# A change to a kernel

A Trainium2 kernel in raw Bass. Each change is traced through the code before it is run; then its result is given, and at the end why.

## The inputs

From the reference program:

~~~python
kernel_name = 'mk_gnn_ffn_d2_gnn_r8_30ad30'
~~~

The reference program's inputs, by name, type and shape:

~~~text
x: float32 [6250, 256]
src: int32 [100000]
dst: int32 [100000]
L0_gnn_W: float32 [256, 256]
L0_gnn_a_l: float32 [1, 4, 64]
L0_gnn_a_r: float32 [1, 4, 64]
L0_ffn_Wr: float32 [256, 8]
L0_ffn_br: float32 [8]
L0_ffn_W1: float32 [8, 256, 512]
L0_ffn_b1: float32 [8, 512]
L0_ffn_W2: float32 [8, 512, 256]
L0_ffn_b2: float32 [8, 256]
L0_ffn_gamma: float32 [256]
L0_ffn_beta: float32 [256]
L1_gnn_W1: float32 [512, 256]
L1_gnn_g1: float32 [512]
L1_gnn_b1: float32 [512]
L1_gnn_W2: float32 [256, 512]
L1_gnn_g2: float32 [256]
L1_gnn_b2: float32 [256]
L1_ffn_gate_w: float32 [256, 8]
L1_ffn_gate_b: float32 [8]
L1_ffn_w1: float32 [8, 256, 1024]
L1_ffn_b1: float32 [8, 1024]
L1_ffn_w2: float32 [8, 1024, 256]
L1_ffn_b2: float32 [8, 256]
~~~

## The kernel

This version passes the check below. Parts that the changes do not touch are left out, as marked.

~~~python
from contextlib import ExitStack
import concourse.bass as bass
from concourse import mybir
ALU = mybir.AluOpType
ACT = mybir.ActivationFunctionType
AX = mybir.AxisListType
F32 = mybir.dt.float32
F16 = mybir.dt.float16
BF16 = mybir.dt.bfloat16
I32 = mybir.dt.int32
P = 128
N = 6250
D = 256
TILES = 49
# ... lines 15 to 19 left out
EP, EC = P, 782
SHORT = E - (EP - 1) * EC
PADDED = EC - SHORT
ET = 880
PAIR_BITS = 8
PAIR = 1 << PAIR_BITS
PAIRS = ET // 2
TD = 832
HALF = ET // 2
QUAD = 4
QUADS = 4
RING = QUADS * QUAD
DONE = 16 * QUAD
# ... lines 33 to 37 left out
FIRST = EC // BATCH - LATER
# ... lines 39 to 43 left out
OCTS = ET // OCT
# ... lines 45 to 48 left out
CODES = 16
KEYS = 12 + CODES
LOCALS = (ET + P - 1) // P
LAST_LOCAL = ET - (LOCALS - 1) * P
# ... lines 53 to 59 left out
assert 0 < SHORT <= EC and (E + TILES * (PAIR - 1)) // PAIR <= PAIRS and ET % RING == 0
# ... lines 61 to 70 left out
def setup(nc, c, ctx):
    sb = lambda name, shape, dt: ctx.enter_context(nc.sbuf_tensor(name, shape, dt))
    c.iota = sb("iota", [P, ET], F32)
    c.iota16 = sb("iota16", [P, ET], F16)
# ... lines 75 to 80 left out
    c.zeros = sb("zeros", [P, EC], F32)
    c.zeros16 = sb("zeros16", [P, HALF], F16)
# ... lines 83 to 85 left out
    with nc.Block() as block:
        @block.gpsimd
        def _(pool):
            nc.gpsimd.iota(c.iota[:, :], [[1, ET]], base=0, channel_multiplier=0,
                           allow_small_or_imprecise_dtypes=True).then_inc(made, 1)
            nc.gpsimd.iota(c.iota16[:, :], [[1, ET]], base=0, channel_multiplier=0,
# ... lines 92 to 99 left out
        def _(dve):
            dve.wait_ge(made, 7)
            dve.tensor_scalar(c.ident[:, :], c.iota[:, 0:P], c.pidx[:, 0:1], None, ALU.is_equal)
            dve.tensor_scalar(c.ident16[:, :], c.iota[:, 0:P], c.pidx[:, 0:1], None, ALU.is_equal)
# ... lines 104 to 125 left out
                body(t - lag, (t - lag) % u, (t - lag) // u)
def stepped(eng, stages, total, u):
    whole = total // u * u
    for t in range(u):
        for lag, body in stages:
            if t >= lag:
                body(t - lag, (t - lag) % u, (t - lag) // u)
    with eng.Fori(1, total // u) as i:
        for k in range(u):
            for lag, body in stages:
                body(i * u + (k - lag), (k - lag) % u, i - 1 if k < lag else i)
    for t in range(whole, total + max(lag for lag, _ in stages)):
        for lag, body in stages:
            if t - lag < total:
                body(t - lag, (t - lag) % u, (t - lag) // u)
def sort_edges(nc, c, x, src, dst):
    c.phase = "sort"
    sem = lambda name: nc_sem(nc, c, name)
    trio = c.trio
    place_ready, onehot, paid, spread, placed, unpacked = (
        sem(s) for s in "place_ready onehot paid spread placed unpacked".split())
    cleared, emptied_table, positioned, copied, passed, padded, beyond = (
# ... lines 148 to 154 stand in the diff
        {t: sem(f"{s}_{t}") for t in ("dst", "src")}
        for s in ("split totalled summed based ended table masked scanned picked usedhit "
                  "pos_whole").split())
    tailed, offset, diagonal, shifted = (
# ... lines 159 to 165 stand in the diff
        sb = lambda name, shape, dt: ctx.enter_context(nc.sbuf_tensor(f"sort_{name}", shape, dt))
        ps = lambda name, shape: ctx.enter_context(nc.psum_tensor(f"sort_{name}", shape, F32))
        keys = {t: sb(f"key_{t}", [EP, EC], I32) for t in ("src", "dst")}
        others = {t: sb(f"oth_{t}", [EP, EC], I32) for t in ("src", "dst")}
        tmp_i = sb("tmp_i", [EP, EC], I32)
        pay1, pay2 = sb("pay1", [EP, EC], F32), sb("pay2", [EP, EC], F32)
        hi16 = {t: sb(f"hi16_{t}", [EP, EC], F16) for t in ("src", "dst")}
        both16 = {t: sb(f"both16_{t}", [EP, EC], F16) for t in ("src", "dst")}
        shift = {t: sb(f"shift_{t}", [EP, EC], I32) for t in ("src", "dst")}
        masks = sb("masks", [EP, 2 * BOTH, EC], F16)
        tail, tail_i = sb("tail", [EP, BOTH], F32), sb("tail_i", [EP, BOTH, 2], I32)
        off_i, off_parts = sb("off_i", [EP, 2, 2 * BOTH], I32), sb("off_parts", [EP, 2 * BOTH, 2], F32)
        diag = sb("diag", [EP, 4, 2, EP], F16)
# ... lines 179 to 185 stand in the diff
        nt, inc = (sb(n, [P, TILES], F32) for n in ("nt", "inc"))
        off = sb("off", [P, 2 * BOTH], F32)
        col_i, col_f, endc = sb("col_i", [TILES, 2], I32), sb("col_f", [TILES, 1], F32), sb("endc", [TILES, 1], F32)
# ... lines 189 to 195 stand in the diff
        codes = room[:, 0:ET * CODES].bitcast(BF16).rearrange("p (t f) -> p t f", f=CODES)
# ... lines 197 to 202 stand in the diff
        ps_pos = ps("pos", [P, 2, 512])
        block = ctx.enter_context(nc.Block())
        halves = lambda t: t.rearrange("p (a b) -> p a b", a=2)
        @block.sync
        def _(sp):
            sp.wait_ge(padded, 4)
            for t, (key, other) in (("dst", (dst, src)), ("src", (src, dst))):
                for to, of in ((keys[t], key), (others[t], other)):
                    sp.dma_start(to[0:EP - 1, :], of[0:(EP - 1) * EC].rearrange("(p c) -> p c", p=EP - 1)
                                 ).then_inc(loaded[t], 16)
                    sp.dma_start(to[EP - 1:EP, 0:SHORT], of[(EP - 1) * EC:E].rearrange("(p c) -> p c", p=1)
                                 ).then_inc(loaded[t], 16)
            sp.dma_start(c.x0[0:N, :], x[:, :]).then_inc(filled, 16)
            sp.dma_start(c.x0[N:NP, :], c.zeros[0:PADS, 0:D]).then_inc(filled, 16)
            sp.dma_start(c.slots_in[0:X1 * SLOTS, :].rearrange("(p r) d -> p r d", p=P),
                         c.zeros[:, 0:D].unsqueeze(1).broadcast_to([P, X1 * SLOTS // P, D])).then_inc(filled, 16)
            sp.wait_ge(cleared, 1)
            sp.dma_start(c.slots_dst[0:P * TD, :].rearrange("(p t) w -> p t w", p=P), back[:, :, :]
                         ).then_inc(emptied_table, 16)
            sp.wait_ge(evicted, 1)
            sp.dma_start(c.codes[:, :], codes[:, :, :].rearrange("p t f -> p (t f)")).then_inc(local_stored, 16)
            sp.wait_ge(evicted, 4)
            sp.dma_start(c.locals[0:(LOCALS - 1) * P, :].rearrange("(k t) p -> t k p", t=P),
                         local[:, 0:(LOCALS - 1) * P].rearrange("t (k p) -> t k p", p=P)).then_inc(local_stored, 16)
            sp.dma_start(c.locals[(LOCALS - 1) * P:ET, :], local[0:LAST_LOCAL, (LOCALS - 1) * P:LOCALS * P]
                         ).then_inc(local_stored, 16)
            sp.wait_ge(local_stored, 48)
            sp.wait_ge(filled, 48)
        @block.gpsimd
        def _(pool):
            for t in ("dst", "src"):
                pool.memset(keys[t][:, SHORT:EC], NP + P).then_inc(padded, 1)
                pool.memset(others[t][:, SHORT:EC], 0).then_inc(padded, 1)
# ... lines 236 to 253 left out
                    batch(i, s)
            for s in range(FIRST % 4):
                pool.wait_ge(sent[s], (FIRST // 4) * (16 * B))
                batch(FIRST // 4, s)
            for s in range(4):
                pool.wait_ge(sent[s], 16 * B * (FIRST // 4 + (s < FIRST % 4)))
        bits = {"dst": 7, "src": PAIR_BITS}
        runs = {"dst": TD, "src": PAIRS}
        ranks = {"dst": ps_pos, "src": accs[0]}
        steps = {"dst": [0], "src": [0]}
        def stepper(t):
            n = steps[t]
            def step(ins):
                ins.then_inc(split[t], 1)
                n[0] += 1
                dve_of[0].wait_ge(split[t], n[0])
            return step
        dve_of = [None]
        def dve_keys(dve, t):
            step = stepper(t)
            key, oth = keys[t], others[t]
            dve.wait_ge(loaded[t], 64)
# ... lines 276 to 289 stand in the diff
                step(dve.tensor_copy(plo[:, :], key[:, :]))
                step(dve.tensor_scalar(tmp_i[:, :], oth[:, :], 7, None, ALU.bitwise_and))
                step(dve.tensor_scalar(oth[:, :], oth[:, :], 3, None, ALU.arith_shift_right))
                step(dve.tensor_copy(pay2[:, :], oth[:, :]))
                step(dve.tensor_scalar(ptile[:, :], plo[:, :], 8.0, 8.0, ALU.mult, ALU.add))
                step(dve.tensor_tensor(pay1[:, :], ptile[:, :], tmp_i[:, :], ALU.add))
        def dve_rank(dve, t, first, last):
            def marks(q):
                if t == "src":
                    dve.wait_ge(shifted["dst"], 4 * q + 12)
                for b, one in ((2 * q, ONE), (2 * q + 1, SECOND)):
                    dve.tensor_scalar(masks[:, bass.ds(b, 1), :].rearrange("p a c -> p (a c)"), hi16[t][:, :],
                                      c.iota[0:EP, bass.ds(b, 1)], float(one), ALU.is_equal, ALU.mult
                                      ).then_inc(masked[t], 1)
            def both(q, k, more):
                dve.wait_ge(masked[t], 2 * q + 2)
                dve.wait_ge(tailed[t], q + 1)
                dve.wait_ge(picked[t], q + 1)
                dve.tensor_tensor_scan(cum[:, k, :], masks[:, bass.ds(2 * q, 1), :].rearrange("p a c -> p (a c)"),
                                       masks[:, bass.ds(2 * q + 1, 1), :].rearrange("p a c -> p (a c)"), 0.0,
                                       ALU.add, ALU.add).then_inc(scanned[t], 1)
                if more:
                    marks(q + 1)
                dve.wait_ge(scanned[t], q + 1)
                dve.tensor_copy(tail[:, bass.ds(q, 1)], cum[:, k, EC - 1:EC]).then_inc(tailed[t], 1)
                dve.wait_ge(usedhit[t], q + 1)
                dve.scalar_tensor_tensor(out=hit[:, k, :], in0=both16[t][:, :], scalar=c.iota[0:EP, bass.ds(q, 1)],
                                         in1=cum[:, k, :], op0=ALU.is_equal, op1=ALU.mult).then_inc(picked[t], 1)
# ... lines 318 to 326 left out
        def dve_offsets(dve, t, bucket_of):
            step = stepper(t)
            whole, many = float(1 << bits[t]), runs[t]
# ... lines 330 to 356 left out
            dve.tensor_scalar(ge[:, 0:many], c.iota[0:TILES, 0:many], endc[:, 0:1], None, ALU.is_ge).then_inc(based[t], 1)
            dve.wait_ge(table[t], 1)
            if t == "dst":
                step(dve.tensor_copy(bucket_of[0:1, :].rearrange("p (a b) -> p a b", a=2), accs[0][0:1, :, 0:many // 2]))
# ... lines 361 to 364 left out
        def dve_positions(dve, t):
            step = stepper(t)
            key, oth = keys[t], others[t]
            dve.wait_ge(pos_whole[t], 1)
            step(dve.tensor_copy(halves(tmp_i[:, :]), ranks[t][0:EP, :, 0:HC]))
            step(dve.tensor_scalar(key[:, :], tmp_i[:, :], 2, 1023, ALU.arith_shift_right, ALU.bitwise_and))
            step(dve.tensor_scalar(tmp_i[:, :], tmp_i[:, :], 12, None, ALU.arith_shift_right))
            step(dve.tensor_tensor(tmp_i[:, :], tmp_i[:, :], key[:, :], ALU.subtract))
            step(dve.tensor_tensor(tmp_i[:, :], tmp_i[:, :], shift[t][:, :], ALU.mult))
            step(dve.tensor_tensor(key[:, :], key[:, :], tmp_i[:, :], ALU.add))
            dve.wait_ge(shifted[t], 2 * TILES + 10)
            step(dve.tensor_tensor(halves(tmp_i[:, :]), halves(key[:, :]), accs[1][0:EP, :, 0:HC], ALU.add))
            step(dve.tensor_scalar(key[:, :], tmp_i[:, :], 127, None, ALU.bitwise_and))
            lo, at = (plo, ptile) if t == "src" else (turn_lo, turn_at)
            step(dve.tensor_copy(lo[:, :], key[:, :]))
            step(dve.tensor_scalar(key[:, :], tmp_i[:, :], 7, None, ALU.arith_shift_right))
            step(dve.tensor_copy(at[:, :], key[:, :]))
# ... lines 382 to 385 left out
        @block.vector
        def _(dve):
            dve.memset(out_of[:, :], 0.0).then_inc(beyond, 1)
            dve.tensor_scalar(edge[:, :], c.pidx[:, :], float(EP - 1), None, ALU.is_equal).then_inc(beyond, 1)
            dve.wait_ge(beyond, 2)
            dve.tensor_scalar(out_of[:, HC - PADDED:HC], c.iota[:, 0:PADDED], float(P), float(ET * P + P - 1), ALU.mult,
                              ALU.add).then_inc(beyond, 1)
            dve.wait_ge(beyond, 3)
            dve.tensor_scalar(out_of[:, :], out_of[:, :], edge[:, 0:1], None, ALU.mult).then_inc(beyond, 1)
            dve_of[0] = dve
            dve.memset(off[:, :], 0.0).then_inc(beyond, 1)
            dve.wait_ge(beyond, 5)
            dve_keys(dve, "dst")
            dve_rank(dve, "dst", 0, BOTH - 1)
            dve_offsets(dve, "dst", c.buc_d)
            dve_keys(dve, "src")
            dve_rank(dve, "src", 0, MIDDLE)
            dve_positions(dve, "dst")
            dve_rank(dve, "src", MIDDLE, BOTH - 1)
            dve_offsets(dve, "src", c.buc_s)
            dve_positions(dve, "src")
            def factors(t, k, turn):
# ... lines 408 to 417 stand in the diff
                ins.then_inc(unpacked, 1)
                n[0] += 1
                dve.wait_ge(unpacked, n[0])
            dve.wait_ge(placed, 1)
            step(dve.tensor_copy(halves(u1[:, :]), accs[0][:, :, 0:HALF]))
            step(dve.tensor_scalar(u2[:, :], u1[:, :], 3, None, ALU.arith_shift_right))
            step(dve.tensor_scalar(c.loc_s[:, :], u2[:, :], -1.0, None, ALU.add))
            step(dve.tensor_scalar(u2[:, :], u1[:, :], 7, None, ALU.bitwise_and))
            step(dve.tensor_scalar(halves(u3[:, :]), accs[1][:, :, 0:HALF], -8.0, float(ZROW), ALU.mult, ALU.add))
            step(dve.tensor_tensor(c.idx_s[:, 0:ET], u3[:, :], u2[:, :], ALU.subtract))
            step(dve.tensor_copy(c.deg[:, :], psd[:, 0:TILES]))
            dve.sem_inc(local_ready, 1)
            fields = ((0, 4, 5, 3), (4, 4, 3, 3), (8, 8, 0, 7))
            step(dve.tensor_scalar(u2[:, :], u1[:, :], 3, None, ALU.arith_shift_right))
            step(dve.tensor_scalar(u2[:, :], u2[:, :], -1.0, None, ALU.add))
            for at, many, shift, low in fields:
                step(dve.tensor_scalar(u3[:, :], u2[:, :], shift, low, ALU.arith_shift_right, ALU.bitwise_and))
                step(dve.tensor_copy(field[:, :], u3[:, :]))
                step(dve.tensor_tensor(codes[:, :, at:at + many], field[:, :].unsqueeze(2).broadcast_to([P, ET, many]),
                                       c.iota[:, 0:many].unsqueeze(1).broadcast_to([P, ET, many]), ALU.is_equal))
            dve.sem_inc(evicted, 1)
            dve.wait_ge(turned, 1)
# ... lines 440 to 444 left out
            step(dve.tensor_scalar(c.idx_s[:, ET:ET + RING], u2[:, 0:RING], 0.0, None, ALU.mult))
        @block.scalar
        def _(act):
# ... lines 448 to 459 left out
            def pay(t, k, turn):
                act.wait_ge(place_ready, t + 1)
                act.wait_ge(spread, t + 1)
# ... lines 463 to 465 left out
            stepped(act, [(0, pay)], EC, U)
# ... lines 467 to 517 left out
        def _(pe):
# ... lines 519 to 532 left out
                for q in range(2):
                    for k in range(4):
                        add_offset(pe, "dst", 8 * i + 4 * q + k, k)
                    add_rank(pe, "src", 2 * i + q, q)
            add_offset(pe, "dst", TILES - 1, 0)
            whole_offsets(pe, "dst")
            with pe.Fori(TILES // 8, BOTH // 2) as i:
                add_rank(pe, "src", 2 * i, 0)
                add_rank(pe, "src", 2 * i + 1, 1)
            add_rank(pe, "src", BOTH - 1, 0)
            whole_ranks(pe, "src")
            totals(pe, "src")
            empty_offsets(pe, "src")
            with pe.Fori(0, TILES // 4) as i:
                for k in range(4):
                    add_offset(pe, "src", 4 * i + k, k)
            add_offset(pe, "src", TILES - 1, 0)
            whole_offsets(pe, "src")
            pe.sem_inc(spread, U)
            pe.wait_ge(onehot, 1)
            for acc in accs:
                for a in range(2):
# ... lines 555 to 560 stand in the diff
                    for a in range(2):
                        pe.matmul(acc[:, a, 0:HALF], l12[:, k, m, :], hot[:, k, a * HALF:(a + 1) * HALF],
                                  start=False, stop=False)
                pe.matmul(psd[:, 0:TILES], dlo[:, k, :], dhi[:, k, :], start=False, stop=False
                          ).then_inc(spread, 1)
            stepped(pe, [(0, place)], EC, U)
            for acc in accs:
                for a in range(2):
                    pe.matmul(acc[:, a, 0:HALF], c.zeros16[:, 0:P], c.zeros16[:, :], start=False, stop=True)
            pe.matmul(psd[:, 0:TILES], c.zeros16[:, 0:P], c.zeros16[:, 0:TILES], start=False,
                      stop=True).then_inc(placed, 1)
            pe.wait_ge(local_ready, 1)
            for k in range(LOCALS):
                n = min(P, ET - k * P)
                at = (k % 4) * P
                last = pe.transpose(ps_pos[0:n, k // 4, at:at + P], c.loc_s[:, k * P:k * P + n], c.ident[:, :])
            last.then_inc(turned, 1)
def normalise(dve, sem, rooted, g, x, out, st, mean, rstd, var, done=0):
    tmp = var
    n = [0]
    def step(ins):
        ins.then_inc(sem, 1)
        n[0] += 1
        dve.wait_ge(sem, done + n[0])
# ... lines 585 to 602 left out
def root(pool, c, sem, rooted, passed, g, rstd, var, done=0):
# ... lines 604 to 609 left out
def attention_tables(dve, c, wide, col, whole, five, tabled):
    n = [0]
    def step(ins):
        ins.then_inc(tabled, 1)
        n[0] += 1
        dve.wait_ge(tabled, n[0])
# ... lines 616 to 619 left out
    step(dve.tensor_tensor(c.other[:, :, 1:5, :], five[:, :, 1:5].unsqueeze(3).broadcast_to([P, OCTS, 4, 5]),
                           five[:, :, :].unsqueeze(2).broadcast_to([P, OCTS, 4, 5]), ALU.not_equal))
# ... lines 622 to 624 left out
    step(dve.tensor_scalar(c.owner[:, :, 1:5], five[0:TILES, :, 1:5], c.pidx[0:TILES, 0:1], None, ALU.is_equal))
    step(dve.tensor_copy(c.owner[:, :, 0], c.owner[:, :, 1]))
    step(dve.tensor_copy(whole[:, 0, :], c.iota[:, 0:P]))
    for k, (at, many, shift, low) in enumerate(((12, 4, 5, 3), (16, 4, 3, 3), (20, 8, 0, 7))):
        step(dve.tensor_scalar(whole[:, 1, :], whole[:, 0, :], shift, low, ALU.arith_shift_right, ALU.bitwise_and))
        step(dve.tensor_copy(wide[:, k, :], whole[:, 1, :]))
        step(dve.tensor_scalar(col[:, 0:1], c.pidx[:, :], -float(at), None, ALU.add))
        step(dve.tensor_scalar(col[:, 1:2], col[:, 0:1], 0.0, FAR, ALU.is_ge, ALU.mult))
        step(dve.tensor_scalar(col[:, 2:3], col[:, 0:1], float(many), None, ALU.is_lt))
        step(dve.tensor_tensor(col[:, 1:2], col[:, 1:2], col[:, 2:3], ALU.mult))
        step(dve.tensor_scalar(wide[:, k, :], wide[:, k, :], col[:, 0:1], col[:, 1:2], ALU.not_equal, ALU.mult))
    step(dve.tensor_tensor(wide[:, 3, :], wide[:, 0, :], wide[:, 1, :], ALU.add))
    step(dve.tensor_tensor(wide[:, 4, :], wide[:, 3, :], wide[:, 2, :], ALU.add))
# ... lines 638 to 641 left out
    for h in range(HEADS):
        step(dve.tensor_scalar(col[:, 5:6], col[:, 3:4], float(h), None, ALU.is_equal))
        step(dve.tensor_tensor(col[:, 6:7], col[:, 5:6], col[:, 4:5], ALU.mult))
        step(dve.tensor_scalar(c.sel[:, h, :], wide[:, 4, :], col[:, 6:7], None, ALU.add))
def project_heads(nc, c, W, a_l, a_r):
    c.phase = "heads"
    sem = lambda name: nc_sem(nc, c, name)
    wloaded, rooted, lnstep, normed, turned, xt_made, projected, evac, passed, pieced, cut, tabled = (
        sem(s) for s in "wloaded rooted lnstep normed turned xt_made projected evac passed pieced cut tabled".split())
    xin, stored = [sem("xin0"), sem("xin1")], [sem("stored0"), sem("stored1")]
    with ExitStack() as ctx:
        sb = lambda name, shape, dt: ctx.enter_context(nc.sbuf_tensor(f"heads_{name}", shape, dt))
# ... lines 654 to 662 left out
        wide, col = sb("wide", [P, 5, P], F32), sb("col", [P, 16], F32)
# ... lines 664 to 667 left out
        def _(sp):
            sp.dma_start(w[:, :, 0:D], W.rearrange("(k p) d -> p k d", p=P)).then_inc(wloaded, 16)
            for j, a in enumerate((a_l, a_r)):
                sp.dma_start(al[:, j, :], a.rearrange("a h d -> a (h d)").broadcast_to([P, D])).then_inc(wloaded, 16)
# ... lines 672 to 679 left out
        def _(dve):
            n = [0]
            def step(ins):
                ins.then_inc(lnstep, 1)
                n[0] += 1
                dve.wait_ge(lnstep, n[0])
            dve.sem_inc(normed, 2)
            attention_tables(dve, c, wide, col, whole, five, tabled)
# ... lines 688 to 695 left out
            def pieces(g, s):
# ... lines 697 to 699 left out
                if isinstance(g, int) and g == GROUPS - 1:
                    last = own[:, UNROLL - 1, :]
                    dve.tensor_scalar(bad[:, 0, :], c.valid[:, 0:1].broadcast_to([P, HEADS]), -FAR, FAR, ALU.mult, ALU.add
# ... lines 703 to 777 left out
def gather_rows(pool, few, table, ring, gathered, freed, copied, passed, total=ET):
    with pool.Fori(0, total // RING) as i:
        for h in range(QUADS):
            pool.wait_ge(copied, QUADS * i + h + 1)
            pool.wait_ge(freed, (QUADS * i + h) * QUAD + QUAD)
            pool.sem_inc(passed, 1)
            for k in range(QUAD):
                pool.indirect_dma_start(out=ring[:, QUAD * h + k, :], out_offset=None, in_=table[:, :],
                                        in_offset=bass.IndirectOffsetOnAxis(ap=few[:, h, k:k + 1], axis=0)
                                        ).then_inc(gathered[h], 16)
def first_indices(nc, idx, few, copied):
    for k in range(QUADS):
        nc.scalar.copy(few[:, k, :], idx[:, QUAD * k:QUAD * k + QUAD]).then_inc(copied, 1)
def next_indices(nc, act, idx, few, gathered, copied, q, k, turn_):
    act.wait_ge(gathered[k], DONE * turn_ + DONE)
    nc.scalar.copy(few[:, k, :], idx[:, bass.ds(q * QUAD + RING, QUAD)]).then_inc(copied, 1)
def one_hots(dve, c, local, oh, q, k, compare):
    return dve.tensor_tensor(oh[:, QUAD * k:QUAD * k + QUAD, :], c.iota[:, 0:P].unsqueeze(1).broadcast_to([P, QUAD, P]),
                             local[:, bass.ds(q * QUAD, QUAD)].unsqueeze(2).broadcast_to([P, QUAD, P]), compare)
def attend(nc, c):
    c.phase = "attend"
    W = HD + 1
    sem = lambda name: nc_sem(nc, c, name)
    (copied, passed, turned, evicted, spread, reduced, chain, chained, scaled, located, looked, scoring, scored,
     exped, weighed, oh_made, scattered, added, fallen, rescaled, tables, tabled) = (
        sem(s) for s in ("copied passed turned evicted spread reduced chain chained scaled located looked "
# ... lines 804 to 808 left out
    with ExitStack() as ctx:
        sb = lambda name, shape, dt: ctx.enter_context(nc.sbuf_tensor(f"attend_{name}", shape, dt))
# ... lines 811 to 813 left out
        line = sb("line", [P, 2, OCT * P], F16)
# ... lines 815 to 826 left out
        ps_key = ps("key", [P, OCT * P], BF16)
# ... lines 828 to 832 left out
        def _(sp):
            sp.sem_inc(located, 2)
            def codes(o, k, turn):
                sp.wait_ge(turned, o + 1)
                with nc.allow_non_contiguous_dma("sixteen numbers beside each row"):
                    sp.dma_start(row[:, slots(k), TW:RW].bitcast(BF16),
                                 c.codes[:, bass.ds(o * (OCT * CODES), OCT * CODES)].rearrange("p (t f) -> p t f", f=CODES)
                                 ).then_inc(coded[k], 16)
            def lines(o, k, turn):
                sp.wait_ge(located, o + 1)
                sp.dma_start(line[:, k % 2, :], c.locals[bass.ds(o * OCT, OCT), :].rearrange("(a t) p -> a (t p)", a=1)
                             .broadcast_to([P, OCT * P])).then_inc(lined[k % 2], 16)
            stepped(sp, [(0, codes), (1, lines)], OCTS, ROWS)
        @block.gpsimd
        def _(pool):
            pool.memset(keys[:, :, :], 0.0).then_inc(emptied, 1)
            def fetch(o, k, turn):
                pool.wait_ge(copied, o + 1)
                for h in range(2):
                    pool.wait_ge(weighed, o * OCT + QUAD * h + QUAD)
                    pool.sem_inc(passed, 1)
                    for m in range(QUAD * h, QUAD * h + QUAD):
# ... lines 855 to 859 left out
        def _(pe):
            pe.sem_inc(spread, 2 * ODD)
# ... lines 862 to 876 left out
            def turn_keys(o, k, turn):
                pe.wait_ge(coded[k], 16 * turn + 16)
                pe.wait_ge(evicted, o + 1)
                for h in range(2):
                    pe.wait_ge(gathered[2 * k + h], DONE * turn + DONE)
                    for m in range(QUAD * h, QUAD * h + QUAD):
# ... lines 883 to 885 left out
            def spread_pair(o, k, j):
# ... lines 887 to 891 left out
                last.then_inc(spread, 1)
            def spread_first(o, k, turn):
                pe.wait_ge(evicted, o + 2)
                spread_pair(o, k, 0)
            def look(o, k, turn):
# ... lines 897 to 911 left out
            def scatter_first(o, k, turn):
                pe.wait_ge(oh_made, o + 1)
                scatter_pair(o, k, 0)
            pair = lambda body, j: lambda o, k, turn: body(o, k, j)
# ... lines 916 to 919 left out
        def _(act):
# ... lines 921 to 926 left out
            def evict(o, k, turn):
                act.wait_ge(turned, o + 1 + ROWS)
                act.wait_ge(spread, o * ODD + ODD)
                nc.scalar.copy(keys[0:KEYS, k % 2, :], ps_key[0:KEYS, :]).then_inc(evicted, 1)
                if not isinstance(o, int) or o + ROWS < OCTS:
                    nc.scalar.copy(few[:, k, :], c.idx_s[:, bass.ds((o + ROWS) * OCT, OCT)]
                                   ).then_inc(copied, 1)
            def exponentials(o, k, turn):
# ... lines 935 to 938 left out
            def weigh(lo, hi):
                def body(o, k, turn):
# ... lines 941 to 947 left out
            def falls(o, k, turn):
# ... lines 949 to 952 left out
        def _(dve):
# ... lines 954 to 968 left out
            def reduce_pair(o, k, j):
                dve.wait_ge(spread, o * ODD + j + 2 * ODD + 1)
# ... lines 971 to 973 left out
            def follow(o, k, turn):
                dve.wait_ge(reduced, o * ODD + ODD + 2)
                dve.tensor_tensor(cand[:, :, :, :], pmax[:, k % 2].unsqueeze(2).broadcast_to([P, HEADS, 5, 5]),
                                  c.other[:, bass.ds(o, 1), :, :].broadcast_to([P, HEADS, 5, 5]), ALU.add
# ... lines 978 to 992 left out
            def locate(o, k, turn):
                dve.wait_ge(lined[k % 2], 32 * turn + 16 * (k // 2) + 16)
                dve.wait_ge(looked, o + 1)
                dve.tensor_scalar(oht[:, k % 2, :], line[:, k % 2, :], c.pidx[:, 0:1], None, ALU.is_equal
                                  ).then_inc(located, 1)
            def hots(o, k, turn):
                dve.wait_ge(scattered, o * ODD + ODD)
                dve.tensor_tensor(oh[:, OCT * (k % 2):OCT * (k % 2) + OCT, :],
                                  c.iota[:, 0:P].unsqueeze(1).broadcast_to([P, OCT, P]),
                                  c.loc_s[:, bass.ds(o * OCT, OCT)].unsqueeze(2).broadcast_to([P, OCT, P]), ALU.is_equal
                                  ).then_inc(oh_made, 1)
            def score(o, k, turn):
# ... lines 1005 to 1018 left out
            def find_first(o, k, turn):
                find(o, 0)
            def find_rest(o, k, turn):
                for j in range(1, ODD):
                    find(o, j)
            def rescale(o, k, turn):
# ... lines 1025 to 1027 left out
                dve.tensor_tensor(at, at, fall[:, k, 1, :].unsqueeze(2).broadcast_to([P, HEADS, W]), ALU.mult
# ... lines 1029 to 1036 left out
            pair = lambda body, j: lambda o, k, turn: body(o, k, j)
# ... lines 1038 to 1042 left out
def close_attention(nc, c):
    c.phase = "close"
    W = D + 4
    sem = lambda name: nc_sem(nc, c, name)
    rooted, lnstep, summed, normed, used, passed, counted, allsummed = (
        sem(s) for s in "rooted lnstep summed normed used passed counted allsummed".split())
    xin, stored = [sem("xin0"), sem("xin1")], [sem("stored0"), sem("stored1")]
    with ExitStack() as ctx:
        sb = lambda name, shape, dt: ctx.enter_context(nc.sbuf_tensor(f"close_{name}", shape, dt))
# ... lines 1052 to 1066 left out
        def _(dve):
            dve.sem_inc(summed, 2)
            def body(g, s, j):
# ... lines 1070 to 1075 left out
                dve.tensor_tensor(att, att, den[:, :, :].unsqueeze(3).broadcast_to([P, UNROLL, HEADS, HD]), ALU.mult
# ... lines 1077 to 1117 left out
def choose_experts(nc, c, Wr, br):
    c.phase = "choose"
    sem = lambda name: nc_sem(nc, c, name)
    loaded, step, given, expd = (sem(s) for s in "loaded step given expd".split())
    with ExitStack() as ctx:
        sb = lambda name, shape, dt: ctx.enter_context(nc.sbuf_tensor(f"choose_{name}", shape, dt))
# ... lines 1124 to 1130 left out
        def _(sp):
            sp.dma_start(wr[:, :, :], Wr.rearrange("(k p) e -> p k e", p=P)).then_inc(loaded, 16)
            sp.dma_start(brow[:, :], br.rearrange("(a e) -> a e", a=1).broadcast_to([P, X0])).then_inc(loaded, 16)
# ... lines 1134 to 1149 left out
        def _(dve):
# ... lines 1151 to 1173 left out
            for m in range(2):
# ... lines 1175 to 1178 left out
                do(dve.tensor_scalar(eq[:, :], c.iota[:, 0:X0], one[:, 4 + m:5 + m], 4.0, ALU.is_equal, ALU.mult))
# ... lines 1180 to 1187 left out
def experts0(nc, c, W1, b1, W2, b2, gamma, beta):
# ... lines 1189 to 1191 left out
    sem = lambda name: nc_sem(nc, c, name)
    (wloaded, wready, rooted, lnstep, turned, xt_made, hidden, gelued, mixed, emptied, passed, step, out, copied) = (
        sem(s) for s in ("wloaded wready rooted lnstep turned xt_made hidden gelued mixed emptied passed step "
                         "out copied").split())
    xin, stored = [sem("xin0"), sem("xin1")], [sem("stored0"), sem("stored1")]
    sent = [sem(f"sent{k}") for k in range(2)]
    with ExitStack() as ctx:
        sb = lambda name, shape, dt: ctx.enter_context(nc.sbuf_tensor(f"experts0_{name}", shape, dt))
# ... lines 1200 to 1215 left out
        def _(sp):
            for m in range(2):
# ... lines 1218 to 1220 left out
                with nc.allow_non_contiguous_dma("a bias, one element to a partition"):
                    sp.dma_start(b1s[:, m, :], b1[bass.ds(e, 1)].rearrange("a (k p) -> p (a k)", p=P)
                                 ).then_inc(wloaded, 16)
                sp.dma_start(b2s[:, m, :], b2[bass.ds(e, 1)].broadcast_to([P, D])).then_inc(wloaded, 16)
            for t, d in ((gam, gamma), (bet, beta)):
                sp.dma_start(t[:, :], d.rearrange("(a e) -> a e", a=1).broadcast_to([P, D])).then_inc(wloaded, 16)
# ... lines 1227 to 1311 left out
        def _(dve):
# ... lines 1313 to 1326 left out
            bias = b2s[:, 0:1, :].broadcast_to([P, UNROLL, D])
            wide = lambda t: t[:, :].unsqueeze(1).broadcast_to([P, UNROLL, D])
            def body(g, s, j):
# ... lines 1330 to 1340 left out
                dve.tensor_tensor(yo[:, s], yo[:, s], wide(gam), ALU.mult).then_inc(step, 1)
                dve.wait_ge(step, at + UNROLL + 2)
                dve.tensor_tensor(yo[:, s], yo[:, s], wide(bet), ALU.add).then_inc(step, 1)
# ... lines 1344 to 1348 left out
def prepare_conv(nc, c):
    c.phase = "prep"
    sem = lambda name: nc_sem(nc, c, name)
    rooted, lnstep, normed, passed, step, powd, returned, unpacked = (
        sem(s) for s in "rooted lnstep normed passed step powd returned unpacked".split())
    xin, stored = [sem("xin0"), sem("xin1")], [sem("stored0"), sem("stored1")]
    with ExitStack() as ctx:
        sb = lambda name, shape, dt: ctx.enter_context(nc.sbuf_tensor(f"prep_{name}", shape, dt))
# ... lines 1357 to 1385 left out
        def _(dve):
# ... lines 1387 to 1393 left out
            def body(g, s, j):
# ... lines 1395 to 1397 left out
                dis = c.dis[:, bass.ds(g * UNROLL, UNROLL)].unsqueeze(2).broadcast_to([P, UNROLL, D])
# ... lines 1399 to 1411 left out
def aggregate(nc, c, tag, table):
    c.phase = tag
    sem = lambda name: nc_sem(nc, c, name)
    copied, passed, oh_made, scattered, added = (sem(s) for s in "copied passed oh_made scattered added".split())
    gathered = [sem(f"gathered{k}") for k in range(QUADS)]
    with ExitStack() as ctx:
        few = ctx.enter_context(nc.sbuf_tensor(f"{tag}_few", [P, QUADS, QUAD], I32))
        sent = ctx.enter_context(nc.sbuf_tensor(f"{tag}_sent", [P, RING, D], F32))
        oh = ctx.enter_context(nc.sbuf_tensor(f"{tag}_oh", [P, RING, P], F32))
        ps_sum = ctx.enter_context(nc.psum_tensor(f"{tag}_sum", [P, 2 * QUAD, 512], F32))
# ... lines 1422 to 1426 left out
        def _(act):
            first_indices(nc, c.idx_d, few, copied)
            indices = lambda q, k, turn_: next_indices(nc, act, c.idx_d, few, gathered, copied, q, k, turn_)
            skewed(act, [(0, indices)], TD // QUAD, QUADS)
        @block.tensor
        def _(pe):
            pe.sem_inc(scattered, RING)
            def scatter(q, k, turn_):
                pe.wait_ge(oh_made, q + 1)
                pe.wait_ge(gathered[k], DONE * turn_ + DONE)
                for m in range(QUAD):
                    pe.wait_ge(added, q * QUAD + m + 1)
                    pe.matmul(ps_sum[:, QUAD * (k % 2) + m, 0:D], oh[:, QUAD * k + m, :], sent[:, QUAD * k + m, :],
                              start=True, stop=True).then_inc(scattered, 1)
            skewed(pe, [(0, scatter)], TD // QUAD, QUADS)
        @block.vector
        def _(dve):
            dve.sem_inc(added, 8)
            def hots(q, k, turn_):
                dve.wait_ge(scattered, q * QUAD + QUAD)
                one_hots(dve, c, c.loc_d, oh, q, k, ALU.is_equal).then_inc(oh_made, 1)
            def add(q, k, turn_):
                for m in range(QUAD):
                    tile = q * QUAD + m
# ... lines 1451 to 1454 left out
                    dve.tensor_tensor(here, here, ps_sum[:, QUAD * (k % 2) + m, 0:D], ALU.add).then_inc(added, 1)
            skewed(dve, [(0, hots), (1, add)], TD // QUAD, QUADS)
            dve.wait_ge(added, TD + 8)
def conv_hidden(nc, c, W1t, g1, b1, W2t):
# ... lines 1459 to 1463 left out
    sem = lambda name: nc_sem(nc, c, name)
    (wloaded, scaled, turned, xt_made, hidden, statted, kept, passed, step, rooted, relued, sent, emptied, out) = (
        sem(s) for s in ("wloaded scaled turned xt_made hidden statted kept passed step rooted relued sent emptied "
                         "out").split())
    stored = [sem("stored0"), sem("stored1")]
    with ExitStack() as ctx:
        sb = lambda name, shape, dt: ctx.enter_context(nc.sbuf_tensor(f"conv_{name}", shape, dt))
# ... lines 1471 to 1481 left out
        with nc.Block() as block:
            @block.sync
            def _(sp):
                sp.dma_start(w1[:, :, :], W1t.rearrange("(k p) f -> p k f", p=P)).then_inc(wloaded, 16)
                sp.dma_start(w2[:, :, :], W2t.rearrange("(k p) f -> p k f", p=P)).then_inc(wloaded, 16)
                with nc.allow_non_contiguous_dma("norm weights, one element to a partition"):
# ... lines 1488 to 1491 left out
            def _(dve):
                dve.sem_inc(turned, 14)
                def body(g, s, j):
                    acc = c.acc[:, bass.ds(g * (UNROLL * D), UNROLL * D)].rearrange("p (k d) -> p k d", d=D)
                    dis = c.dis[:, bass.ds(g * UNROLL, UNROLL)].unsqueeze(2).broadcast_to([P, UNROLL, D])
                    dve.wait_ge(turned, g * UNROLL + 14)
                    dve.tensor_tensor(ag[:, :, :], acc, dis, ALU.mult).then_inc(scaled, 1)
                    for m in range(2 * FC):
                        f, half = m // 2, m % 2
                        n = LAST if isinstance(g, int) and half else NH
# ... lines 1502 to 1615 left out
def close_conv(nc, c, g2, b2, gate_w, gate_b):
    c.phase = "closeconv"
    sem = lambda name: nc_sem(nc, c, name)
# ... lines 1619 to 1622 left out
    with ExitStack() as ctx:
        sb = lambda name, shape, dt: ctx.enter_context(nc.sbuf_tensor(f"closeconv_{name}", shape, dt))
# ... lines 1625 to 1631 left out
        with nc.Block() as block:
            @block.sync
            def _(sp):
                for t, d in ((gam, g2), (bet, b2), (gb, gate_b)):
                    sp.dma_start(t[:, :], d.rearrange("(a e) -> a e", a=1).broadcast_to([P, d.shape[0]])
# ... lines 1637 to 1640 left out
            def _(pe):
# ... lines 1642 to 1652 left out
                def add_squares(g, s, j):
                    pe.wait_ge(squared, g + 1)
                    for k in range(UNROLL):
                        real = vones if isinstance(g, int) and k == UNROLL - 1 else c.ones
# ... lines 1657 to 1667 left out
            def _(dve):
# ... lines 1669 to 1675 left out
                def scale(g, s, j):
                    dis = c.dis[:, bass.ds(g * UNROLL, UNROLL)].unsqueeze(2).broadcast_to([P, UNROLL, D])
# ... lines 1678 to 1682 left out
                wide = mean[:, :].unsqueeze(1).broadcast_to([P, UNROLL, D])
                def square(g, s, j):
                    dve.wait_ge(used, g + 1)
                    dve.tensor_tensor(view(g), view(g), wide, ALU.subtract).then_inc(done2, 1)
# ... lines 1687 to 1693 left out
                twice = c.ident[:, :].unsqueeze(1).broadcast_to([P, 2, P])
# ... lines 1695 to 1697 left out
                dve.tensor_tensor(halved(rstd), vcol[:, 2:4].unsqueeze(2).broadcast_to([P, 2, P]), twice, ALU.mult
# ... lines 1699 to 1720 left out
        def _(dve):
            dve.sem_inc(normed, 2)
            view = lambda g: c.acc[:, bass.ds(g * (UNROLL * D), UNROLL * D)].rearrange("p (k d) -> p k d", d=D)
            wide = lambda t: t[:, :].unsqueeze(1).broadcast_to([P, UNROLL, D])
            def body(g, s, j):
# ... lines 1726 to 1732 left out
                do(dve.tensor_tensor(x3[:, s], view(g), wide(gam), ALU.mult), 1)
                do(dve.tensor_tensor(x3[:, s], x3[:, s], wide(bet), ALU.add), 2)
# ... lines 1735 to 1741 left out
                dve.tensor_tensor(c.logit[:, bass.ds(g * (UNROLL * X1), UNROLL * X1)].rearrange("p (k e) -> p k e", e=X1),
                                  psg[:, s, 0:UNROLL * X1].rearrange("p (k e) -> p k e", e=X1),
                                  gb[:, :].unsqueeze(1).broadcast_to([P, UNROLL, X1]), ALU.add).then_inc(taken, 1)
# ... lines 1745 to 1783 left out
def route(nc, c):
    c.phase = "route"
    sem = lambda name: nc_sem(nc, c, name)
    step, given, peed = (sem(s) for s in "step given peed".split())
    T8 = TILES * X1
    with ExitStack() as ctx:
        sb = lambda name, shape, dt: ctx.enter_context(nc.sbuf_tensor(f"route_{name}", shape, dt))
        p, e, oh, inc, tot, before, tmp = (sb(n, [P, T8], F32) for n in "p e oh inc tot before tmp".split())
        mx, sm, pm, idx, pos, kept, to, node = (sb(n, [P, TILES], F32) for n in "mx sm pm idx pos kept to node".split())
# ... lines 1793 to 1796 left out
        w8 = lambda t: t[:, :].unsqueeze(2).broadcast_to([P, TILES, X1])
# ... lines 1798 to 1811 left out
        def _(dve):
# ... lines 1813 to 1826 left out
            eight = c.iota[:, 0:X1].unsqueeze(1).broadcast_to([P, TILES, X1])
# ... lines 1828 to 1830 left out
            do(dve.tensor_tensor(te(oh), w8(idx), eight, ALU.is_equal))
# ... lines 1832 to 1852 left out
            do(dve.tensor_tensor(to[:, :], pos[:, :], node[:, :], ALU.subtract))
            do(dve.tensor_tensor(to[:, :], to[:, :], kept[:, :], ALU.mult))
            do(dve.tensor_tensor(c.put[:, :], to[:, :], node[:, :], ALU.add))
def dispatch(nc, c):
    c.phase = "dispatch"
    sem = lambda name: nc_sem(nc, c, name)
    copied, passed, free = (sem(s) for s in "copied passed free".split())
    xin, sent = [sem("xin0"), sem("xin1")], [sem("sent0"), sem("sent1")]
    with ExitStack() as ctx:
        sb = lambda name, shape, dt: ctx.enter_context(nc.sbuf_tensor(f"dispatch_{name}", shape, dt))
# ... lines 1863 to 1872 left out
        def _(pool):
            pool.sem_inc(free, 2)
            def send(g, s, turn, before):
                pool.wait_ge(xin[s], 16 * turn + 16)
# ... lines 1877 to 1893 left out
def experts1(nc, c, w1, b1, w2, b2):
# ... lines 1895 to 1898 left out
    sem = lambda name: nc_sem(nc, c, name)
    (turned, xt_made, hidden, relued, mixed, emptied, wfree, yfree, passed) = (
        sem(s) for s in "turned xt_made hidden relued mixed emptied wfree yfree passed".split())
    loaded, stored = [sem("loaded0"), sem("loaded1")], [sem("stored0"), sem("stored1")]
    with ExitStack() as ctx:
        sb = lambda name, shape, dt: ctx.enter_context(nc.sbuf_tensor(f"experts1_{name}", shape, dt))
# ... lines 1905 to 1918 left out
        def _(sp):
            def load(e, s, j):
# ... lines 1921 to 1926 left out
                with nc.allow_non_contiguous_dma("a bias, one element to a partition"):
                    sp.dma_start(b1s[:, s, :], b1[one].rearrange("a (k p) -> p (a k)", p=P)).then_inc(loaded[s], 16)
                sp.dma_start(b2s[:, s, :], b2[one].broadcast_to([P, D])).then_inc(loaded[s], 16)
# ... lines 1930 to 2005 left out
def combine(nc, c, out):
    c.phase = "combine"
    BIG = 3.4028234663852886e38
    sem = lambda name: nc_sem(nc, c, name)
    copied, passed, summed, step, gated = (sem(s) for s in "copied passed summed step gated".split())
    xin, got, stored = ([sem(f"{n}0"), sem(f"{n}1")] for n in ("xin", "got", "stored"))
    with ExitStack() as ctx:
        sb = lambda name, shape, dt: ctx.enter_context(nc.sbuf_tensor(f"combine_{name}", shape, dt))
# ... lines 2014 to 2063 left out
        def _(act):
# ... lines 2065 to 2073 left out
            def store(g, s):
                act.wait_ge(summed, g + 3)
                if isinstance(g, int):
# ... lines 2077 to 2093 left out
def build(nc, a, out):
    c = Ctx()
    with ExitStack() as ctx:
# ... lines 2097 to 2099 left out
        sb = lambda name, shape, dt: ctx.enter_context(nc.sbuf_tensor(name, shape, dt))
        c.x0, c.x1, c.xn1, c.x2, c.xn2, c.x3, c.xn3, c.t_x = (
            dram(name, [NP, D]) for name in ("x0", "x1", "xn1", "x2", "xn2", "x3", "xn3", "t_x"))
        c.t_h, c.locals = dram("t_h", [NP, TW]), dram("locals", [ET, P], F16)
        c.codes = dram("codes", [P, ET * CODES], BF16)
        c.slots_in = dram("slots_in", [X1 * SLOTS + NP, D])
        c.slots_dst = dram("slots_dst", [P * TD + P + ET - TD, 2], I32)
# ... lines 2107 to 2113 left out
        with ExitStack() as early:
            c.trio = early.enter_context(nc.sbuf_tensor("trio", [EP, 3, EC], I32))
            with ExitStack() as att:
                sa = lambda name, shape, dt: att.enter_context(nc.sbuf_tensor(name, shape, dt))
                c.idx_s, c.loc_s, c.buc_s = sa("idx_s", [P, ET + RING], I32), sa("loc_s", [P, ET], F32), sa("buc_s", [1, PAIRS], I32)
# ... lines 2119 to 2170 left out
~~~

## The check

Each version is built for the chip and then run in the instruction-level simulator with its race detector on. The run must end, and the outputs must be finite and agree with the reference within bounds. A version can fail by a data race, a semaphore race, a deadlock, NaN or inf, wrong values, a read of memory that it has not written, or a refusal by the build. The simulator fills memory that was never written with NaN and refuses most reads of bytes that still belong to an earlier tile.

## Change 1, to the kernel above

~~~diff
--- before.py
+++ after.py
@@ -148,7 +148,7 @@
         sem(s) for s in "cleared emptied_table positioned copied passed padded beyond".split())
     local_ready, turned, evicted, local_stored = (
         sem(s) for s in "local_ready turned evicted local_stored".split())
-    filled = sem("filled")
+    filled, degreed = sem("filled"), sem("degreed")
     sent = [sem(f"sent{s}") for s in range(4)]
     loaded = {"dst": sem("loaded_dst"), "src": sem("loaded_src")}
     split, totalled, summed, based, ended, table, masked, scanned, picked, usedhit, pos_whole = (
@@ -159,7 +159,7 @@
         {t: sem(f"{s}_{t}") for t in ("dst", "src")}
         for s in "tailed offset diagonal shifted".split())
     given = sem("given")
-    U = 4
+    U = 8
     B = BATCH
     HC = EC // 2
     with ExitStack() as ctx:
@@ -179,7 +179,7 @@
         cum, hit = sb("cum", [EP, 2, EC], F32), sb("hit", [EP, 2, EC], F32)
         plo, ptile = sb("plo", [EP, EC], F32), sb("ptile", [EP, EC], F32)
         turn_lo, turn_at = sb("turn_lo", [EP, EC], F32), sb("turn_at", [EP, EC], F32)
-        dst_lo, dst_hi = sb("dst_lo", [EP, EC], F32), sb("dst_hi", [EP, EC], F32)
+        dst_lo, dst_hi = sb("dst_lo", [EP, EC + QUAD], F16), sb("dst_hi", [EP, EC + QUAD], F16)
         tot = sb("tot", [EP, BOTH, 2], F32)
         out_of, edge = sb("out_of", [EP, HC], F32), sb("edge", [EP, 1], F32)
         small_i = sb("small_i", [P, 2, TILES], I32)
@@ -189,7 +189,6 @@
         ge = sb("ge", [TILES, TD], F32)
         lo1 = sb("lo1", [EP, U, P], F16)
         l12 = sb("l12", [EP, U, 2, P], F16)
-        hot = sb("hot", [EP, U, ET], F16)
         dlo, dhi = sb("dlo", [EP, U, P], F16), sb("dhi", [EP, U, TILES], F16)
         few = sb("few", [EP, 4, B, 3], I32)
         room = masks[:, :, :].rearrange("p b c -> p (b c)")
@@ -197,6 +196,7 @@
         u1, u2, u3, field = (room[:, ET * (CODES + 2 * k):ET * (CODES + 2 * k + 2)].bitcast(dt)
                              for k, dt in enumerate((I32, I32, I32, F32)))
         local = room[:, ET * (CODES + 8):ET * (CODES + 8) + LOCALS * P]
+        hot = room[:, ET * (CODES + 10):ET * (CODES + 10 + U)].rearrange("p (u t) -> p u t", u=U)
         back = sb("back", [P, TD, 2], I32)
         accs = [ps("acc1", [P, 2, 512]), ps("acc2", [P, 2, 512])]
         psd, pss = ps("psd", [P, 512]), ps("pss", [P, 512])
@@ -276,14 +276,14 @@
             step(dve.tensor_scalar(tmp_i[:, :], key[:, :], 7, None, ALU.arith_shift_right))
             step(dve.tensor_copy(hi16[t][:, :], tmp_i[:, :]))
             if t == "dst":
-                step(dve.tensor_copy(dst_hi[:, :], tmp_i[:, :]))
+                step(dve.tensor_copy(dst_hi[:, 0:EC], tmp_i[:, :]))
             step(dve.tensor_scalar(shift[t][:, :], tmp_i[:, :], 1, None, ALU.bitwise_and))
             step(dve.tensor_scalar(tmp_i[:, :], key[:, :], 8, None, ALU.arith_shift_right))
             step(dve.tensor_copy(both16[t][:, :], tmp_i[:, :]))
             step(dve.tensor_scalar(key[:, :], key[:, :], 127, None, ALU.bitwise_and))
             step(dve.tensor_scalar(oth[:, :], oth[:, :], -1.0, float(ZROW), ALU.mult, ALU.add))
             if t == "dst":
-                step(dve.tensor_copy(dst_lo[:, :], key[:, :]))
+                step(dve.tensor_copy(dst_lo[:, 0:EC], key[:, :]))
                 step(dve.tensor_copy(trio[:, 1, :], oth[:, :]))
                 dve.tensor_scalar(trio[:, 2, :], key[:, :], 1.0, None, ALU.add).then_inc(positioned, 1)
             else:
@@ -408,10 +408,16 @@
                 dve.wait_ge(spread, t + 1)
                 dve.tensor_scalar(lo1[:, k, :], c.iota16[0:EP, 0:P], plo[:, bass.ds(t, 1)], None, ALU.is_equal
                                   ).then_inc(place_ready, 1)
-                dve.tensor_scalar(hot[:, k, :], c.iota16[0:EP, :], ptile[:, bass.ds(t, 1)], None, ALU.is_equal)
-                dve.tensor_scalar(dlo[:, k, :], c.iota16[0:EP, 0:P], dst_lo[:, bass.ds(t, 1)], None, ALU.is_equal)
-                dve.tensor_scalar(dhi[:, k, :], c.iota16[0:EP, 0:TILES], dst_hi[:, bass.ds(t, 1)], None,
-                                  ALU.is_equal).then_inc(onehot, 1)
+                if k % QUAD == 0:
+                    dve.wait_ge(spread, t + QUAD)
+                    many = min(QUAD, EC - t) if isinstance(t, int) else QUAD
+                    for to, of, wide in ((dlo, dst_lo, P), (dhi, dst_hi, TILES)):
+                        dve.tensor_tensor(to[:, k:k + many, :],
+                                          c.iota16[0:EP, 0:wide].unsqueeze(1).broadcast_to([EP, many, wide]),
+                                          of[:, bass.ds(t, many)].unsqueeze(2).broadcast_to([EP, many, wide]),
+                                          ALU.is_equal).then_inc(degreed, 1)
+                dve.tensor_scalar(hot[:, k, :], c.iota16[0:EP, :], ptile[:, bass.ds(t, 1)], None, ALU.is_equal
+                                  ).then_inc(onehot, 1)
             stepped(dve, [(0, factors)], EC, U)
             n = [0]
             def step(ins):
@@ -555,6 +561,8 @@
                     pe.matmul(acc[:, a, 0:HALF], c.zeros16[:, 0:P], c.zeros16[:, :], start=True, stop=False)
             pe.matmul(psd[:, 0:TILES], c.zeros16[:, 0:P], c.zeros16[:, 0:TILES], start=True, stop=False)
             def place(t, k, turn):
+                if k % QUAD == 0:
+                    pe.wait_ge(degreed, (2 * U // QUAD) * turn + 2 * (k // QUAD) + 2)
                 pe.wait_ge(onehot, t + 1)
                 pe.wait_ge(paid, t + 1)
                 for m, acc in enumerate(accs):
~~~

### Trace

1. The hunks, in order.
   - Hunk 1: new semaphore `degreed`.
   - Hunk 2: `U` goes from 4 to 8. It sizes `lo1`, `l12`, `dlo`, `dhi`, the `stepped` loops and `pe.sem_inc(spread, U)`.
   - Hunk 3: `dst_lo`, `dst_hi` become F16, width `EC + QUAD` = 786.
   - Hunk 4: the separate `hot` tensor is removed.
   - Hunk 5: `hot` becomes a view of `room`, that is, of `masks`.
   - Hunk 6: the copies into `dst_hi`, `dst_lo` name columns 0:782.
   - Hunk 7: `factors` builds `dlo`/`dhi` four edges at a time with `tensor_tensor`, incrementing `degreed` twice per group. `onehot` moves to the `hot` instruction.
   - Hunk 8: `place` waits on `degreed` when k % 4 == 0.

2. Loop shape with U = 8. `total // u` = 97 and whole = 776. The prefix is t = 0..7 with integers, the loop has i = 1..96 covering t = 8..775, and the tail is t = 776..781 with k = 0..5 and turn 97. Only lag 0 is used, so `i - 1 if k < lag` never applies. DVE, ACT (`stepped(act, [(0, pay)], EC, U)`) and PE (`stepped(pe, [(0, place)], EC, U)`) all take the same U, so their slot numbers agree.

3. Are the `spread` credits right? PE adds 8 at the start and one per `place`, so after place(j) the value is 9 + j. At t = 8, k = 0, `wait_ge(spread, t + 1)` needs 9, which is place(0), the last user of slot 0 of `hot`; place(0) itself waited for `paid`, so pay(0), the last reader of slot 0 of `lo1`, is done too. At t = 781, k = 5, it needs 782, which is place(773), also slot 5. Each increment rides the last matmul of its `place`, and the Trainium skill's tensor engine page has matmuls completing in program order, so the four `hot` matmuls before it are also done. `l12` slots are guarded by ACT's own `act.wait_ge(spread, t + 1)`.

4. Does the group write overrun `dlo` slots still being read? At t = 8 the write covers slots 0..3, last used by place(0)..place(3). The wait is `spread` >= 12, which is 9 + 3. At t = 12 it covers slots 4..7 and waits for 16, place(7). A middle trip, i = 50, k = 4, has t = 404, waits for 408 and so for place(399), whose slot is 7. At the tail, t = 780 has many = 2 and writes slots 4, 5; the wait for 784 means place(775), later than the needed place(773). At t = 0 and t = 4 the waits are 4 and 8, met by the initial credit. The write closes clean.

5. Can the stronger wait deadlock? At t = 12 DVE waits for place(7). That needs `onehot` >= 8, `paid` >= 8 and `degreed` >= 4. DVE has issued `hot` for 0..7 and both groups by then. `place_ready` for t = 12 is issued before the wait, but nothing needed by place(7) follows it. ACT's pay(7) needs `place_ready` 8 and `spread` 8, both met. At the last group place(775) needs only work issued for t <= 775. No cycle appears.

6. `degreed` arithmetic. PE waits for `(2 * U // QUAD) * turn + 2 * (k // QUAD) + 2` = 4·turn + 2·(k//4) + 2. Turn 0 gives 2 at k = 0 and 4 at k = 4. Turn 50, k = 4 gives 204: t = 404 is group 101, and 102 groups times 2 is 204. The tail gives 390 at t = 776 (group 194) and 392 at t = 780 (group 195). Both writes of a group increment it, so `dlo` and `dhi` are complete before slots k..k+3 are read. Only DVE increments it, in strict FIFO order, so no different increments can meet a wait.

7. `onehot` is now on `hot` alone. Place(t) still waits for t + 1. `lo1` reaches ACT through `place_ready`, and PE reads ACT's product after `paid`. Nothing that PE reads lost its signal: `dlo`/`dhi` moved to `degreed`.

8. Does the `hot` view fit, and is it apart from the other views? The elements start at 880·26 = 22880 and end at 880·34 = 29920. The printed `Fori(TILES // 8, BOTH // 2)` followed by `BOTH - 1`, with 49 tiles in pairs, indicates BOTH = 25 (its definition is left out). Then `room` has 50·782 = 39100 elements. `codes` ends at 14080; u1, u2, u3 and `field` end at 880·24 = 21120; `local` ends at 21120 + 7·128 = 22016. All lie below 22880. The slice has 7040 elements = 8·880, so the rearrange is exact.

9. Who still uses those bytes of `masks` when `hot` is first written? The bytes lie in mask rows 29 to 38. DVE writes them in `marks` and waits `masked[t]` >= 2q + 2. DVE scans read them and `dve.wait_ge(scanned[t], q + 1)` follows. A cross-engine reader is suggested by `dve.wait_ge(shifted["dst"], 4 * q + 12)` before the src masks overwrite the dst ones: the PE offset matmuls read masks. For src, does anything hold `hot` until they finish? `dve_positions(dve, "src")` runs before `factors` and contains `dve.wait_ge(shifted[t], 2 * TILES + 10)` = 108. The increments in `add_offset` are left out. The dst guard's step of 4 per two masks means 2 per tile, and its constant means 8 initial credits; 49 tiles bring 106 and the closing 2 make 108. So every src offset matmul has finished. The suspicion closes on that wait.

10. Does PE read `hot` unwritten? Slot 0 is read only after `onehot` >= 1, and each `hot` instruction writes all 880 columns of its slot. The tail uses slots 0..5, each freshly written. The later DVE writes to `codes`, `u1` and the rest follow `placed` and touch other elements.

11. F16 values. `dst_lo` holds 0..127. `dst_hi` holds at most (6272 + 128) >> 7 = 50 for padding, which equals no value in `c.iota16[0:EP, 0:49]`. These integers are exact in F16. The padding edges still contribute nothing to `psd`. Comparing F16 with F16 gives the same ones as before.

12. Are the four extra columns read unwritten? In the loop the largest group start is t = 772, reading 772..775. The tail reads 776..779 and then 780..781 because `many = min(QUAD, EC - t)` = 2. Columns 782..785 are never read. The symbolic slice `bass.ds(t, 4)` does not need the widening either, since it ends at column 775.

13. Legality. Each `tensor_tensor` has shape [128, many, 128] or [128, many, 49], both inputs in SBUF starting at partition 0, one broadcast over groups and one over columns, as in `one_hots`. Equal start quadrants avoid the hang described in the Trainium skill's vector engine page. The output is F16 SBUF, not an accumulation. `dst_lo`/`dst_hi` are no longer `[P, 1]` scalars in these lines, and their producing copies are followed by `step` waits on `split`.

14. Space. Per partition, `hot` frees 7040 bytes and `dst_lo`/`dst_hi` free 3112. `lo1`, `l12`, `dlo` and `dhi` grow by 1024 + 2048 + 1024 + 392 = 4488. The total shrinks. One more semaphore is added; the phase's printed names come to several dozen, and `nc_sem` itself is left out.

15. Forecast. The riskiest access is `hot` over `masks`; it is held back by `dve.wait_ge(shifted[t], 2 * TILES + 10)` in the src positions. The early reuse of four `dlo` slots is closed by `dve.wait_ge(spread, t + QUAD)`. No fault was found. What remains is any left-out reader of `masks` or left-out use of U, so a pass is expected.

Verdict before the run: it passes the check (chance of passing: 88 in 100).

### Result

The version passed the check. It also gave the right result on a Trainium2 chip.

## Why change 1 passed

A near version read memory that it had not written, or went out of bounds:

~~~text
RuntimeError: Attempt to read data for sbuf tensor sort_dst_lo (id: 58) accessed memory that's partially uninitialized
~~~

From that version to this one:

~~~diff
--- before.py
+++ after.py
@@ -411,5 +411,5 @@
                 if k % QUAD == 0:
                     dve.wait_ge(spread, t + QUAD)
-                    many = QUAD if k or not isinstance(t, int) else min(QUAD, EC - t)
+                    many = min(QUAD, EC - t) if isinstance(t, int) else QUAD
                     for to, of, wide in ((dlo, dst_lo, P), (dhi, dst_hi, TILES)):
                         dve.tensor_tensor(to[:, k:k + many, :],
~~~

The place where it could most easily break is the last degree group. `EC` is 782. The copies into `dst_lo[:, 0:EC]` and `dst_hi[:, 0:EC]` write columns 0 to 781, while the tensors now have `EC + QUAD` = 786.

With `U = 8`, the tail covers t = 776 to 781. The group at t = 776 reads 776 to 779. The group at t = 780 has k = 4, and only two edges remain. `many = min(QUAD, EC - t) if isinstance(t, int) else QUAD` gives 2, so columns 780 and 781 are read and slots 4 and 5 are written.

The near version had `QUAD if k or not isinstance(t, int) else min(QUAD, EC - t)`. Since k = 4 is truthy, it took 4 columns, 780 to 783, and the last two were never written. That matches the message "sbuf tensor sort_dst_lo ... partially uninitialized"; `dst_lo` is also the first pair in the loop.

Symbolic groups end at t = 772 and read at most column 775. The deciding rule, that a DVE read of unwritten SBUF bytes is refused, comes from the check's text and the message. The widths and trip counts come from the code. What the near version would do on a chip was not run.

The trace in hindsight. The forecast was right. Step 12 decided it: it ran the tail to t = 780, took `many` = 2 and found columns 782 to 785 unread. Step 8 rests on BOTH = 25, whose definition is left out. Step 9 infers the 8 credits and 2 increments per tile of `shifted` from printed waits, as `add_offset` is left out. Step 14 leaves `nc_sem` unseen. The result settles, for the simulator's run, that the `hot` view over `masks` fits and does not race, that the semaphores suffice and that the build accepts the broadcast operands. The chip's right result shows that its run worked; it does not by itself prove the ordering.

To carry over. When per-element instructions are grouped in an unrolled loop with a tail, work out the last partial group at its actual slot number, and check that its count is clipped to the columns written, not to the padded width of the tensor.
